# First-block gpsimd setup reordered: reciprocal roots interleaved with the normalised-row copies, buffer clearing moved to the vector engine, unused helpers removed

A Trainium2 kernel in raw Bass, reviewed for correctness before it was run.

## The reference

~~~python
import numpy as np
import jax
import jax.numpy as jnp
def _softmax(x, axis=-1):
    return jax.nn.softmax(x, axis=axis)
def _gelu(x):
    return jax.nn.gelu(x, approximate=True)
def _silu(x):
    return jax.nn.silu(x)
def _sigmoid(x):
    return jax.nn.sigmoid(x)
def _layernorm(x, axis=-1, eps=1e-05):
    m = jnp.mean(x, axis=axis, keepdims=True)
    v = jnp.var(x, axis=axis, keepdims=True)
    return (x - m) / jnp.sqrt(v + eps)
def _scatter_add(tgt, idx, src, axis=0):
    return tgt.at[idx].add(src)
def _segment_sum(src, seg, n):
    return jax.ops.segment_sum(src, seg, n)
kernel_name = 'mk_prb_d1_jaxref_r8_0198f3'
def setup_inputs(seed: int=0):
    np.random.seed(seed)
    _w = jnp.asarray
    def _L0_attn_setup():
        import jax, jax.numpy as jnp
        import numpy as np
        CHUNK = 64
        HEADS = 16
        def _chunk_mask(T, cs):
            idx = jnp.arange(T)
            blk = idx // cs * cs
            qb = blk[:, None]
            kb = blk[None, :]
            masked = (qb >= kb) & (idx[None, :] - idx[:, None] - 2 * (kb - qb) >= 1)
            return masked
        key = jax.random.key(seed)
        ks = jax.random.split(key, 6)
        B, T, C = (2, 256, 128)
        w = 0.02
        return {'x': jax.random.normal(ks[0], (B, T, C), jnp.float32), 'Wq': jax.random.normal(ks[1], (C, C), jnp.float32) * w, 'bq': jnp.zeros((C,), jnp.float32), 'Wk': jax.random.normal(ks[2], (C, C), jnp.float32) * w, 'bk': jnp.zeros((C,), jnp.float32), 'Wv': jax.random.normal(ks[3], (C, C), jnp.float32) * w, 'bv': jnp.zeros((C,), jnp.float32), 'Wo': jax.random.normal(ks[4], (C, C), jnp.float32) * w, 'bo': jnp.zeros((C,), jnp.float32), 'attn_scale': jnp.full((1,), 1.0 / np.sqrt(C // HEADS), jnp.float32)}
    _L0_attn_in = _L0_attn_setup()
    def _L0_ffn_setup():
        import jax, jax.numpy as jnp
        import numpy as np
        B, S = (4, 256)
        D_MODEL, D_FF, N_EXPERTS, TOP_K = (128, 512, 8, 2)
        T = B * S
        CAPACITY_FACTOR, MIN_CAP = (1.25, 4)
        CAP = max(int(CAPACITY_FACTOR * (T * TOP_K / N_EXPERTS)), MIN_CAP)
        key = jax.random.key(seed)
        ks = jax.random.split(key, 6)
        def w(k, shape, fan):
            return jax.random.normal(k, shape, jnp.float32) * fan ** (-0.5)
        return {'x': jax.random.normal(ks[0], (B, S, D_MODEL), jnp.float32), 'Wr': w(ks[1], (D_MODEL, N_EXPERTS), D_MODEL), 'W1': w(ks[2], (N_EXPERTS, D_MODEL, D_FF), D_MODEL), 'b1': jnp.zeros((N_EXPERTS, D_FF), jnp.float32), 'W2': w(ks[3], (N_EXPERTS, D_FF, D_MODEL), D_FF), 'b2': jnp.zeros((N_EXPERTS, D_MODEL), jnp.float32), 'fw1': w(ks[4], (D_MODEL, D_FF), D_MODEL), 'fb1': jnp.zeros((D_FF,), jnp.float32), 'fw2': w(ks[5], (D_FF, D_MODEL), D_FF), 'fb2': jnp.zeros((D_MODEL,), jnp.float32)}
    _L0_ffn_in = _L0_ffn_setup()
    _d = {'L0_attn_x': _L0_attn_in['x'], 'L0_attn_Wq': _L0_attn_in['Wq'], 'L0_attn_bq': _L0_attn_in['bq'], 'L0_attn_Wk': _L0_attn_in['Wk'], 'L0_attn_bk': _L0_attn_in['bk'], 'L0_attn_Wv': _L0_attn_in['Wv'], 'L0_attn_bv': _L0_attn_in['bv'], 'L0_attn_Wo': _L0_attn_in['Wo'], 'L0_attn_bo': _L0_attn_in['bo'], 'L0_attn_attn_scale': _L0_attn_in['attn_scale'], 'L0_ffn_Wr': _L0_ffn_in['Wr'], 'L0_ffn_W1': _L0_ffn_in['W1'], 'L0_ffn_b1': _L0_ffn_in['b1'], 'L0_ffn_W2': _L0_ffn_in['W2'], 'L0_ffn_b2': _L0_ffn_in['b2'], 'L0_ffn_fw1': _L0_ffn_in['fw1'], 'L0_ffn_fb1': _L0_ffn_in['fb1'], 'L0_ffn_fw2': _L0_ffn_in['fw2'], 'L0_ffn_fb2': _L0_ffn_in['fb2']}
    _x0 = _d['L0_attn_x']
    _d['L0_attn_x'] = jax.random.normal(jax.random.fold_in(jax.random.key(seed), 1), (8, 512, 128), dtype=_x0.dtype)
    del _x0
    return _d
def reference(L0_attn_x, L0_attn_Wq, L0_attn_bq, L0_attn_Wk, L0_attn_bk, L0_attn_Wv, L0_attn_bv, L0_attn_Wo, L0_attn_bo, L0_attn_attn_scale, L0_ffn_Wr, L0_ffn_W1, L0_ffn_b1, L0_ffn_W2, L0_ffn_b2, L0_ffn_fw1, L0_ffn_fb1, L0_ffn_fw2, L0_ffn_fb2):
    def _L0_attn_ref(x, Wq, bq, Wk, bk, Wv, bv, Wo, bo, attn_scale):
        import jax, jax.numpy as jnp
        import numpy as np
        CHUNK = 64
        HEADS = 16
        def _chunk_mask(T, cs):
            idx = jnp.arange(T)
            blk = idx // cs * cs
            qb = blk[:, None]
            kb = blk[None, :]
            masked = (qb >= kb) & (idx[None, :] - idx[:, None] - 2 * (kb - qb) >= 1)
            return masked
        B, T, C = x.shape
        H = HEADS
        D = C // H
        q = (x @ Wq.T + bq).reshape(B, T, H, D)
        k = (x @ Wk.T + bk).reshape(B, T, H, D)
        v = (x @ Wv.T + bv).reshape(B, T, H, D)
        scores = jnp.einsum('bqhd,bkhd->bhqk', q, k) * attn_scale[0]
        mask = _chunk_mask(T, CHUNK)
        scores = jnp.where(mask[None, None], -jnp.inf, scores)
        attn = jax.nn.softmax(scores, axis=-1)
        out = jnp.einsum('bhqk,bkhd->bqhd', attn, v).reshape(B, T, C)
        return out @ Wo.T + bo
    def _L0_ffn_ref(x, Wr, W1, b1, W2, b2, fw1, fb1, fw2, fb2):
        import jax, jax.numpy as jnp
        import numpy as np
        B, S = (4, 256)
        D_MODEL, D_FF, N_EXPERTS, TOP_K = (128, 512, 8, 2)
        T = B * S
        CAPACITY_FACTOR, MIN_CAP = (1.25, 4)
        CAP = max(int(CAPACITY_FACTOR * (T * TOP_K / N_EXPERTS)), MIN_CAP)
        Bx, Sx, D = x.shape
        Tn = Bx * Sx
        xf = x.reshape(Tn, D)
        logits = xf @ Wr
        probs = jax.nn.softmax(logits, axis=-1)
        scores, experts = jax.lax.top_k(probs, TOP_K)
        scores = scores / jnp.maximum(scores.sum(-1, keepdims=True), 1e-09)
        y_fb = jax.nn.gelu(xf @ fw1 + fb1, approximate=False) @ fw2 + fb2
        y = jnp.zeros_like(xf)
        fb_mask = jnp.zeros((Tn,), bool)
        for e in range(N_EXPERTS):
            assign = experts == e
            w_e = jnp.where(assign, scores, 0.0).sum(-1)
            eligible = assign.any(-1) & ~fb_mask
            rank = jnp.cumsum(eligible.astype(jnp.int32)) - 1
            keep = eligible & (rank < CAP)
            overflow = eligible & ~keep
            fb_mask = fb_mask | overflow
            y = jnp.where(overflow[:, None], y_fb, y)
            idx = jnp.nonzero(keep, size=CAP, fill_value=0)[0]
            valid = jnp.arange(CAP) < keep.sum()
            h = jax.nn.gelu(xf[idx] @ W1[e] + b1[e], approximate=False)
            y_e = h @ W2[e] + b2[e]
            y = y.at[idx].add(y_e * (w_e[idx] * valid)[:, None])
        return y.reshape(Bx, Sx, D)
    x = L0_attn_x
    xn = _layernorm(x, axis=-1)
    x = x + _L0_attn_ref(xn, L0_attn_Wq, L0_attn_bq, L0_attn_Wk, L0_attn_bk, L0_attn_Wv, L0_attn_bv, L0_attn_Wo, L0_attn_bo, L0_attn_attn_scale) + _L0_ffn_ref(xn, L0_ffn_Wr, L0_ffn_W1, L0_ffn_b1, L0_ffn_W2, L0_ffn_b2, L0_ffn_fw1, L0_ffn_fb1, L0_ffn_fw2, L0_ffn_fb2)
    return x
_drawn_inputs = setup_inputs
def setup_inputs(seed=0):
    import zlib
    import numpy as np
    out = dict(_drawn_inputs(seed))
    spreads = {'L0_attn_bq': (0.0, 0.8),
     'L0_attn_bk': (0.0, 2.0),
     'L0_attn_bv': (0.0, 0.449),
     'L0_attn_bo': (0.0, 0.1),
     'L0_ffn_b1': (0.0, 0.343),
     'L0_ffn_b2': (0.0, 0.281),
     'L0_ffn_fb1': (0.0, 0.1),
     'L0_ffn_fb2': (0.0, 0.1)}
    factors = {'L0_attn_Wq': 8.0, 'L0_attn_Wk': 8.0, 'L0_attn_Wv': 8.0, 'L0_attn_Wo': 3.034}
    for name, (base, spread) in spreads.items():
        noise = np.random.default_rng([zlib.crc32(name.encode()), seed]).standard_normal(out[name].shape)
        drawn = base * np.exp(spread * noise) if base else spread * noise
        out[name] = jnp.asarray(drawn.astype(out[name].dtype))
    for name, factor in factors.items():
        out[name] = (out[name] * factor).astype(out[name].dtype)
    return out
~~~

## The kernel before

This version passed the check below.

Parts that the change does not touch are left out, as marked.

~~~python
from contextlib import ExitStack
import concourse.bass as bass
from concourse import mybir
ALU = mybir.AluOpType
ACT = mybir.ActivationFunctionType
AX = mybir.AxisListType
F32 = mybir.dt.float32
BF16 = mybir.dt.bfloat16
I32 = mybir.dt.int32
P = 128
B, T = 8, 512
TOK = B * T
TPB = T // P
NT = TOK // P
H, D = 16, 8
G = 4
W = 32
CHUNK = 64
F = 512
FC = F // P
E, TOPK = 8, 2
CAP = max(int(1.25 * (1024 * TOPK / E)), 4)
SLOTS = E * CAP
ST = [(0, P), (P, P), (2 * P, CAP - 2 * P)]
NPARTS = 3
QROWS = 3 * 32
EPS = 1e-5
FAR = 1.0e6
HUGE = 3.0e38
MASKED = -1.0e30
SROWS = QROWS + 2
SLOT = 1024
UNIT = 1024
RING = 10
class Count:
    def __init__(self, sem, base=0):
        self.sem, self.base, self.n = sem, base, 0
    def inc(self, ins):
        self.n += 1
        ins.then_inc(self.sem, 1)
        return ins
    def wait(self, eng):
        eng.wait_ge(self.sem, self.base + self.n)
def moe_attention_kernel(nc, x, Wq, bq, Wk, bk, Wv, bv, Wo, bo, attn_scale,
                         Wr, W1, b1, W2, b2, fw1, fb1, fw2, fb2, out):
    qp_d = nc.dram_tensor("qp_d", (NPARTS, P, TOK), BF16, kind="Internal").ap()
    kp_d = nc.dram_tensor("kp_d", (NPARTS, P, TOK), BF16, kind="Internal").ap()
    xnT_d = nc.dram_tensor("xnT_d", (P, TOK), F32, kind="Internal").ap()
    xg_d = nc.dram_tensor("xg_d", (SLOTS, P), F32, kind="Internal").ap()
    sh_d = nc.dram_tensor("sh_d", (B + 2, P, P), BF16, kind="Internal").ap()
    y_d = nc.dram_tensor("y_d", (SLOTS, P), F32, kind="Internal").ap()
# ... lines 52 to 54 left out
    with ctx:
        def sb(name, shape, dt=F32, c=ctx):
            return c.enter_context(nc.sbuf_tensor(name, shape, dt))
        def banks(name, n, c, dt=F32):
            return c.enter_context(nc.psum_tensor(name, [P, n, 512], dt))
        def sem(name):
            return ctx.enter_context(nc.semaphore(name))
# ... lines 62 to 67 left out
        BC = [("b2", E * P), ("fb2", P), ("bv", P), ("bo", P)]
# ... lines 69 to 72 left out
        NBC = w0
        bc = sb("bc", [P, NBC])
        scale_s = sb("scale_s", [P, 1])
        NBR = E * FC + FC + 2
# ... lines 77 to 80 left out
        kT = sb("kT", [P, 2, H, T], BF16)
        v_s = sb("v_s", [P, 2, TPB, H, W])
        g1 = sb("g1", [P, 2, TOPK, TPB, P])
        xT2 = sb("xT2", [P, 2, T])
        c12 = ctx.enter_context(ExitStack())
        xn_all = sb("xn_all", [P, NT, P], c=c12)
        xT1 = sb("xT1", [P, 2, T], c=c12)
        fw1_s = sb("fw1_s", [P, F], c=c12)
        fw2_s = sb("fw2_s", [P, FC, P], c=c12)
        hide = sb("hide", [P, P], BF16, c=c12)
        ident_bf = sb("ident_bf", [P, P], BF16, c=c12)
        c1 = ExitStack()
        hfb = sb("hfb", [P, FC, T], c=c1)
        xn_s = sb("xn_s", [P, 2, TPB, P], c=c1)
        xnT = sb("xnT", [P, 2, T], c=c1)
        wr_s = sb("wr_s", [P, E], c=c1)
# ... lines 97 to 124 left out
        pl = banks("pl", 1, c1)
        ph = banks("ph", 2, c1)
        pw = banks("pw", 1, c1)
        py = banks("py", 1, c1)
        s_x = [sem(f"x_loaded{i}") for i in range(4)]
        s_wn = sem("wn_loaded")
# ... lines 131 to 135 left out
        s_c0 = sem("const_chain")
        s_c1 = sem("mask_chain")
        s_clr = sem("buffers_cleared")
        s_clq = sem("spare_rows_filled")
        b_w = sem("b_weights_loaded")
        b_c = sem("b_consts")
        b_ld = [sem(f"b_qk_loaded{i}") for i in range(2)]
        a_ld = [sem(f"qkx_loaded{i}") for i in range(2)]
# ... lines 144 to 149 left out
        s_rs = sem("rstd_ready")
        s_xn = sem("xn_ready")
        s_xnc = sem("xn_kept")
        s_tr = sem("xnT_in_psum")
        s_xnT = sem("xnT_ready")
        s_qk = sem("qk_in_psum")
        s_qs = sem("qs_ready")
        s_p1 = sem("part1_ready")
        s_r1 = sem("rem_ready")
        s_p2 = sem("part2_ready")
        s_p3 = sem("part3_ready")
        s_xst = [sem(f"xnT_stored{i}") for i in range(2)]
        s_xl = [sem(f"xnT_loaded{i}") for i in range(2)]
        s_st = [sem(f"parts_stored{i}") for i in range(2)]
        s_lg = sem("logits_in_psum")
        s_lc = sem("logits_copied")
        s_h = sem("h_in_psum")
        s_g = sem("gelu_done")
        s_y = sem("yfb_in_psum")
        s_yc = sem("yfb_copied")
        s_z = sem("shifted_logits")
        s_e = sem("exp_logits")
        s_el = sem("eligible_ready")
        s_rk = sem("rank_in_psum")
        s_ix = sem("slots_ready")
        s_sc = sem("rows_scattered")
        s_we = [sem(f"expert_loaded{i}") for i in range(2)]
        s_xt = sem("xgT_in_psum")
        s_xtc = sem("xgT_ready")
        s_h2 = sem("expert_h_in_psum")
        s_g2 = sem("expert_gelu_done")
        s_y2 = sem("expert_y_in_psum")
        s_y2c = sem("expert_y_ready")
        s_yst = sem("expert_y_stores_done")
        s_ys = [sem(f"expert_y_stored{i}") for i in range(2)]
        def bcast(name, n=P):
            return bc[:, bc_at[name]:bc_at[name] + n]
        def load_qk(sp, nb, slot, sem):
            for a in range(NPARTS):
                for c in range(NPARTS):
                    r = 32 * a + D * c
                    sp.dma_start(qT[r:r + D, slot, :, :],
                                 qp_d[a].rearrange("(h d) t -> d h t", d=D)[:, :, bass.ds(nb * T, T)]).then_inc(sem, 16)
                    sp.dma_start(kT[r:r + D, slot, :, :],
                                 kp_d[c].rearrange("(h d) t -> d h t", d=D)[:, :, bass.ds(nb * T, T)]).then_inc(sem, 16)
        def load_shifts(sp, n, k):
            sp.dma_start(qT[QROWS:SROWS, k, :, :],
                         sh_d.rearrange("b (a r) t -> (b a) (r t)", a=2)[bass.ds(2 * n, 2), :].rearrange("a (h t) -> a h t", h=H)).then_inc(a_ld[k], 16)
        def rank_bank(e):
            return (pl if e % 2 else pw)[:, 0, 0:NT]
        B1C, FB1C, BQC, BKC = 0, E * FC, E * FC + FC, E * FC + FC + 1
        NG1 = 3
        ROWS = [(c, min(512, NBC - c)) for c in range(0, NBC, 512)]
        def row_bank(c):
            return (py[:, 0, :], ph[:, 0, :], ph[:, 1, :])[c // 512]
        with c1, nc.Block() as block:
            @block.sync
            def _(sp):
                sp.sem_inc(s_st[0], 1)
                sp.sem_inc(s_st[1], 1)
                sp.sem_inc(s_xst[0], 1)
                sp.sem_inc(s_xst[1], 1)
                for c in range(4):
                    t0 = c * NT // 4
                    sp.dma_start(x_all[:, t0:t0 + NT // 4, :],
                                 x_rows[t0 * P:(t0 + NT // 4) * P, :].rearrange("(n p) c -> p n c", p=P)).then_inc(s_x[c], 16)
                    if c == 0:
                        for n, w in enumerate((Wq, Wk, Wv, Wo)):
                            sp.dma_start(wn[:, n, :], w).then_inc(s_wn, 16)
                        sp.dma_start(brows[0:E * FC, :], b1.rearrange("e (c p) -> (e c) p", p=P)).then_inc(s_rows, 16)
                        sp.dma_start(brows[FB1C:FB1C + FC, :], fb1.rearrange("(c p) -> c p", p=P)).then_inc(s_rows, 16)
                        sp.dma_start(brows[BQC:BQC + 1, :], bq.rearrange("(a p) -> a p", a=1)).then_inc(s_rows, 16)
                        sp.dma_start(brows[BKC:BKC + 1, :], bk.rearrange("(a p) -> a p", a=1)).then_inc(s_rows, 16)
                        sp.dma_start(scale_s[:, :],
                                     attn_scale.rearrange("(a p) -> a p", a=1).to_broadcast([P, 1])).then_inc(s_scl, 16)
                        sp.dma_start(wr_s[:, :], Wr).then_inc(s_wl, 16)
                sp.dma_start(bc[:, 0:E * P],
                             b2.rearrange("(a e) p -> a (e p)", a=1).to_broadcast([P, E * P])).then_inc(s_bcr, 16)
                for name, v in (("fb2", fb2), ("bv", bv), ("bo", bo)):
                    sp.dma_start(bc[:, bc_at[name]:bc_at[name] + P],
                                 v.rearrange("(a p) -> a p", a=1).to_broadcast([P, P])).then_inc(s_bcr, 16)
                sp.dma_start(fw1_s[:, :], fw1).then_inc(b_w, 16)
                sp.dma_start(fw2_s[:, :, :], fw2.rearrange("(c p) n -> p c n", p=P)).then_inc(b_w, 16)
                sp.wait_ge(s_zero, 1)
                for half in range(2):
                    sp.dma_start(xg_d.rearrange("(a p n) c -> a p (n c)", a=2, p=P)[half],
                                 g1[:, :, :, :, :].rearrange("p k a j c -> p (k a j c)")[:, 0:SLOTS // 2]).then_inc(s_xgz, 16)
                zeros = v_s[0:D, :, :, :, :].rearrange("p k j h w -> p (k j h w)").bitcast(BF16).rearrange("p (h t) -> p h t", t=T)
                sp.wait_ge(s_clr, 1)
                for buf in (qT, kT):
                    for a in range(NPARTS):
                        r = 32 * a + 3 * D
                        for k in range(2):
                            sp.dma_start(buf[r:r + D, k, :, :], zeros).then_inc(s_clq, 16)
                sp.wait_ge(s_const, 5)
                for k in range(2):
                    sp.dma_start(kT[QROWS:SROWS, k, :, :].rearrange("p h (a t) -> p (h a) t", t=P),
                                 ones_bf[0:2, :].unsqueeze(1).to_broadcast([2, H * T // P, P])).then_inc(s_clq, 16)
                with sp.Fori(0, B // 2) as i:
                    for k in range(2):
                        n = 2 * i + k
                        sp.wait_ge(s_xnT, n + 1)
                        sp.sem_inc(s_pass, 1)
                        sp.dma_start(xnT_d[:, bass.ds(n * T, T)], xnT[:, k, :]).then_inc(s_xst[k], 16)
                        sp.wait_ge(s_p3, 2 * n + 2)
                        sp.wait_ge(s_p2, 2 * n + 2)
                        sp.wait_ge(s_p1, 2 * n + 2)
                        sp.sem_inc(s_pass, 1)
                        for m, d in enumerate((qp_d, kp_d)):
                            sp.dma_start(d.rearrange("j p t -> p j t")[:, :, bass.ds(n * T, T)],
                                         parts[:, k, m, :, :]).then_inc(s_st[k], 16)
                for k in range(2):
                    sp.wait_ge(s_st[k], 32 * (B // 2) + 1)
                    sp.wait_ge(s_xst[k], 16 * (B // 2) + 1)
                for j in range(2):
                    sp.dma_start(xT1[:, j, :], xnT_d[:, 2 * j * T:(2 * j + 1) * T]).then_inc(s_xl[j], 16)
                sp.wait_ge(s_clq, 16 * (2 * NPARTS * 2 + 2))
                for slot in range(2):
                    load_qk(sp, B - 2 + slot, slot, b_ld[slot])
                for k in range(2):
                    sp.dma_start(xT2[:, k, :], xnT_d[:, k * T:(k + 1) * T]).then_inc(a_ld[k], 16)
                sp.wait_ge(s_xgz, 32)
            @block.gpsimd
            def _(pool):
                ch = Count(s_c0)
                pool.sem_inc(s_xnc, 1)
                ch.inc(pool.memset(ident[:, :], 0.0))
                ch.inc(pool.memset(after_bf[:, :], 0.0))
                ch.inc(pool.memset(keep_min[:, :], HUGE))
                pool.memset(g1[:, :, :, :, :], 0.0).then_inc(s_zero, 1)
                pool.memset(ones_bf[:, :], 1.0).then_inc(s_const, 1)
                pool.memset(ones_nt[:, :], 1.0).then_inc(s_const, 1)
                ch.wait(pool)
                pool.affine_select(out=ident[:, :], in_=ident[:, :], compare_op=ALU.not_equal, fill=1.0,
                                   base=0, pattern=[[-1, P]], channel_multiplier=1).then_inc(s_const, 1)
                pool.affine_select(out=after_bf[:, :], in_=after_bf[:, :], compare_op=ALU.is_ge, fill=-1.0,
                                   base=0, pattern=[[1, P]], channel_multiplier=-1).then_inc(s_const, 1)
                for lo, base, step, channel, fill in ((CHUNK, -CHUNK, 0, 1, 0.0), (CHUNK, CHUNK, 1, -1, 0.0),
                                                      (0, 0, 1, -1, 0.0), (0, CHUNK - 1, 0, -1, HUGE)):
                    half = keep_min[:, lo:lo + CHUNK]
                    ch.inc(pool.affine_select(out=half, in_=half, compare_op=ALU.is_ge, fill=fill, base=base,
                                              pattern=[[step, CHUNK]], channel_multiplier=channel))
                    ch.wait(pool)
                for e in range(E):
                    ins = pool.memset(w8[:, e:e + 1], float(E - e))
                ins.then_inc(s_const, 1)
                ch.inc(pool.memset(mhalf[:, :], -0.5))
                ch.wait(pool)
                for c in range(4):
                    pool.wait_ge(s_bs, 3 * c + 3)
                    tiles = slice(c * NT // 4, (c + 1) * NT // 4)
                    pool.tensor_tensor(rstd[:, tiles], vare[:, tiles], mhalf[:, tiles], ALU.pow).then_inc(s_rs, 1)
                pool.memset(v_s[:, :, :, :, :], 0.0).then_inc(s_clr, 1)
                with pool.Fori(0, B // 2) as i:
                    for k in range(2):
                        n = 2 * i + k
                        pool.wait_ge(s_xn, n + 1)
                        pool.tensor_copy(xn_all[:, bass.ds(n * TPB, TPB), :], xn_s[:, k, :, :]).then_inc(s_xnc, 1)
                ch = Count(s_c1)
                ch.inc(pool.memset(hide[:, :], 0.0))
                ch.inc(pool.memset(ident_bf[:, :], 0.0))
                ch.wait(pool)
                pool.affine_select(out=ident_bf[:, :], in_=ident_bf[:, :], compare_op=ALU.not_equal, fill=1.0,
                                   base=0, pattern=[[-1, P]], channel_multiplier=1).then_inc(b_c, 1)
                for lo, base, step, channel, fill in ((0, 0, -1, 1, MASKED), (0, CHUNK - 1, 0, -1, MASKED),
                                                      (CHUNK, -CHUNK, -1, 1, MASKED), (CHUNK, -CHUNK, 0, 1, 0.0)):
                    chunk = hide[:, lo:lo + CHUNK]
                    ch.inc(pool.affine_select(out=chunk, in_=chunk, compare_op=ALU.is_ge, fill=fill, base=base,
                                              pattern=[[step, CHUNK]], channel_multiplier=channel))
                    ch.wait(pool)
                pool.sem_inc(b_c, 1)
                pool.wait_ge(s_clq, 16 * (2 * NPARTS * 2 + 2))
                pool.memset(v_s[:, :, :, :, D:D + 1], 1.0).then_inc(s_clr, 1)
                pool.wait_ge(s_clr, 2)
                pool.wait_ge(s_xnc, B + 1)
            @block.vector
            def _(dve):
                dve.sem_inc(s_qs, 1)
                dve.sem_inc(s_lc, 1)
                dve.sem_inc(s_yc, 1)
                def layer_norm(n, k, ch):
                    if not isinstance(n, int) or n >= 2:
                        dve.wait_ge(s_tr, n)
                        dve.wait_ge(s_xnc, n)
                    for j in range(TPB):
                        ins = dve.tensor_scalar(xn_s[:, k, j, :],
                                                x_all[:, n * TPB + j, :] if isinstance(n, int)
                                                else x_all[:, bass.ds(n * TPB + j, 1), :].rearrange("p a c -> p (a c)"),
                                                mv[:, n * TPB + j, 0:1] if isinstance(n, int) else mv[:, bass.ds(n * TPB + j, 1), 0],
                                                rstd[:, n * TPB + j:n * TPB + j + 1] if isinstance(n, int)
                                                else rstd[:, bass.ds(n * TPB + j, 1)], ALU.subtract, ALU.mult)
                        ch.inc(ins)
                    ch.wait(dve)
                    dve.sem_inc(s_xn, 1)
                def statistics(c):
                    tiles = range(c * NT // 4, (c + 1) * NT // 4)
                    dve.wait_ge(s_x[c], 16)
                    for t in tiles:
                        ins = dve.bn_stats(stats[:, t, :], x_all[:, t, :])
                    ins.then_inc(s_bs, 1)
                    dve.wait_ge(s_bs, 3 * c + 1)
                    for t in tiles:
                        ins = dve.bn_aggr(mv[:, t, :], stats[:, t, :])
                    ins.then_inc(s_bs, 1)
                    dve.wait_ge(s_bs, 3 * c + 2)
                    dve.tensor_scalar(vare[:, tiles[0]:tiles[-1] + 1], mv[:, tiles[0]:tiles[-1] + 1, 1], EPS, None,
                                      ALU.add).then_inc(s_bs, 1)
                def batch(i, k, ch, last=False):
                    n = 2 * i + k
                    for m, col in ((0, BQC), (1, BKC)):
                        dve.wait_ge(s_qk, 2 * n + m + 1)
                        if m == 0:
                            dve.tensor_scalar(qs[:, m, :], pq[:, m, :], bT[:, col:col + 1], scale_s[:, :],
                                              ALU.add, ALU.mult).then_inc(s_qs, 1)
                        else:
                            dve.tensor_scalar(qs[:, m, :], pq[:, m, :], bT[:, col:col + 1], None,
                                              ALU.add).then_inc(s_qs, 1)
                    if k == 1 and not last:
                        dve.wait_ge(s_rs, i + 2)
                    if not last:
                        layer_norm(n + 1, (k + 1) % 2, ch)
                    for m in range(2):
                        dve.wait_ge(s_p1, 2 * n + m + 1)
                        dve.tensor_tensor(rem[:, m, :], qs[:, m, :], parts[:, k % 2, m, 0, :], ALU.subtract).then_inc(s_r1, 1)
                    dve.wait_ge(s_lg, n + 1)
                    dve.tensor_copy(logits[:, bass.ds(n * TPB, TPB), :],
                                    pl[:, 0, 0:TPB * E].rearrange("p (j e) -> p j e", e=E)).then_inc(s_lc, 1)
                    for m in range(2):
# ... lines 378 to 382 left out
                def fallback_out(f):
                    dve.wait_ge(s_y, f + 1)
                    dve.tensor_tensor(yfb_all[:, bass.ds((2 * f + 1) * TPB, TPB), :],
                                      py[:, 0, :].rearrange("p (j c) -> p j c", c=P),
                                      bcast("fb2").unsqueeze(1).to_broadcast([P, TPB, P]), ALU.add).then_inc(s_yc, 1)
                PER = 2 * TPB
                ch = Count(s_dv)
                statistics(0)
                dve.wait_ge(s_rs, 1)
# ... lines 392 to 395 left out
                dve.wait_ge(s_scl, 16)
                batch(0, 0, Count(s_dv, PER // 2))
                for c in range(2, 4):
                    statistics(c)
                dve.wait_ge(s_bcr, 16 * 4)
                with dve.Fori(0, B // 2 - 1) as i:
                    cl = Count(s_dv, PER + i * PER)
                    batch(i, 1, cl)
                    batch(i, 2, cl)
                    assert cl.n == PER
                batch(B // 2 - 1, 1, None, last=True)
                ch = Count(s_dv, PER * (B // 2))
                dve.wait_ge(s_lc, B + 1)
                dve.wait_ge(s_const, 5)
                def bc8(a):
                    return a.unsqueeze(2).to_broadcast([P, NT, E])
                mx, sm, p1, p2, fb, fbn, t1, t2 = (rsm[:, j, :] for j in range(8))
                w8b = w8[:, :].unsqueeze(1).to_broadcast([P, NT, E])
                def step(ins):
                    ch.inc(ins)
                    ch.wait(dve)
                ch.inc(dve.memset(fb, 0.0))
                step(dve.tensor_reduce(mx, logits[:, :, :], AX.X, ALU.max))
                dve.tensor_tensor(tmp[:, :, :], logits[:, :, :], bc8(mx), ALU.subtract).then_inc(s_z, 1)
# ... lines 420 to 436 left out
                step(dve.reciprocal(t1, t1))
                ch.inc(dve.tensor_tensor(p1, p1, t1, ALU.mult))
                ch.inc(dve.tensor_tensor(p2, p2, t1, ALU.mult))
                def slots_of(e):
                    ch.inc(dve.tensor_scalar(slotk[:, :, e], rank_bank(e), float(e * CAP - 1), None, ALU.add))
                for e in range(E):
                    a = e % 2
# ... lines 444 to 453 left out
                slots_of(E - 1)
                ch.inc(dve.tensor_scalar(fbn, fb, -1.0, 1.0, ALU.mult, ALU.add))
                step(dve.tensor_copy(wgt[:, 2, :], fb))
                both = ((0, p1, m1, tmp, t1), (1, p2, m2, tmp2, t2))
                for m, p, mask, prod, t in both:
                    ch.inc(dve.tensor_tensor(prod[:, :, :], slotk[:, :, :], mask[:, :, :], ALU.mult))
                ch.wait(dve)
                for m, p, mask, prod, t in both:
                    ch.inc(dve.tensor_reduce(t, prod[:, :, :], AX.X, ALU.add))
                    ch.inc(dve.tensor_tensor(wgt[:, m, :], p, fbn, ALU.mult))
                ch.wait(dve)
                for m, p, mask, prod, t in both:
                    ch.inc(dve.tensor_tensor(t, t, fbn, ALU.mult))
                ch.wait(dve)
                for m, p, mask, prod, t in both:
                    ch.inc(dve.scalar_tensor_tensor(out=t, in0=fb, scalar=FAR, in1=t, op0=ALU.mult, op1=ALU.add))
                ch.wait(dve)
                for m, p, mask, prod, t in both:
                    ch.inc(dve.tensor_copy(idx[:, m, :], t))
                ch.wait(dve)
                dve.sem_inc(s_ix, 1)
            @block.scalar
            def _(act):
# ... lines 477 to 485 left out
                def gelus(i, k, chunks):
                    for c in chunks if k == 1 else ():
                        act.wait_ge(s_h, FC * i + c + 1)
                        act.activation(hfb[:, c, :], ph[:, c % 2, :], ACT.Gelu,
                                       bias=bT[:, FB1C + c:FB1C + c + 1]).then_inc(s_g, 1)
                def batch(i, k, last=False):
# ... lines 492 to 504 left out
                batch(0, 0)
                with act.Fori(0, B // 2 - 1) as i:
                    for k in (1, 2):
                        batch(i, k)
# ... lines 509 to 512 left out
            def _(pe):
# ... lines 514 to 521 left out
                def fb_first(f, chunks):
                    for c in chunks:
                        if c >= 2:
                            pe.wait_ge(s_g, FC * f + c)
                        pe.matmul(ph[:, c % 2, :], fw1_s[:, c * P:(c + 1) * P], xnT[:, 1, :],
                                  start=True, stop=True).then_inc(s_h, 1)
                def fb_second(f, tiles):
# ... lines 529 to 531 left out
                    for t in tiles:
                        for c in range(FC):
                            mm = pe.matmul(py[:, 0, t * P:(t + 1) * P], hfb[:, c, t * P:(t + 1) * P],
                                           fw2_s[:, c, :], start=(c == 0), stop=(c == FC - 1))
                    if TPB - 1 in tiles:
                        mm.then_inc(s_y, 1)
                def transpose_xn(n, k):
                    pe.wait_ge(s_xn, n + 1)
                    for j in range(TPB):
                        mm = pe.transpose(pt[:, 0, j * P:(j + 1) * P], xn_s[:, k % 2, j, :], ident[:, :])
                    mm.then_inc(s_tr, 1)
                def batch(i, k, last=False):
# ... lines 544 to 567 left out
                pe.wait_ge(b_w, 32)
                with pe.Fori(0, B // 2 - 1) as i:
                    for k in (1, 2):
                        batch(i, k)
# ... lines 572 to 578 left out
        NS = H * 10 // 8
        HS = NS // 4
        TS = 17
# ... lines 582 to 584 left out
        def slot_bank(s):
            return 4 if s % 2 else 2 * (s // 2 % 2)
        cm = ExitStack()
        hT = sb("hT", [P, 2, FC, CAP], c=cm)
# ... lines 589 to 602 left out
        pm = banks("pm", 6, cm)
        ph = banks("ph2", 2, cm)
        py = ph[:, 0:1, :]
        p_turn = ph[:, 1, 0:CAP]
        p_shift = ph[:, 1, 0:P // 2].bitcast(BF16)
        b_i = sem("b_first_maxima_ready")
        b_s = sem("b_scores_in_psum")
# ... lines 610 to 619 left out
        def slot_pieces(s):
            out, at = [], 0
            for h in range(H):
                for qt in range(TPB):
                    done, n = 0, TPB - qt
                    while done < n:
                        g = at // 8
                        m = min(n - done, 4 - at % 4)
                        if g == s:
                            out.append((h, qt, qt + done, m, at % 8))
                        at += m
                        done += m
            return out
        with cm, nc.Block() as block:
            @block.sync
            def _(sp):
# ... lines 636 to 639 left out
                HB = B // 4
                with sp.Fori(1, HB) as i:
                    for k in range(2):
                        next_qk(2 * i + k, k)
                        sp.wait_ge(s_y, B // 2 - 1 + 2 * i + k)
                        sp.sem_inc(s_pass, 1)
                        sp.dma_start(xT1[:, k, :], xnT_d[:, bass.ds((4 * i + 2 * k) * T, T)]).then_inc(s_xl[k], 16)
                sp.wait_ge(s_sc, 16 * TOPK * NT)
                with sp.Fori(0, HB) as i:
                    for k in range(2):
                        next_qk(B // 2 + 2 * i + k, k)
                        for j in range(2):
                            e = 2 * (2 * i + k) + j
                            sp.wait_ge(s_y2, e + 1)
                            sp.sem_inc(s_pass, 1)
                            sp.dma_start(w1_s[:, j, :], W1.rearrange("e d f -> (e d) f")[bass.ds(e * P, P), :]).then_inc(s_we[j], 16)
                            sp.dma_start(w2_s[:, j, :, :],
                                         W2.rearrange("e f d -> (e f) d")[bass.ds(e * F, F), :].rearrange("(c p) n -> p c n", p=P)).then_inc(s_we[j], 16)
                            sp.dma_start(xg_s[:, j, 0:2, :],
                                         xg_d[bass.ds(e * CAP, 2 * P), :].rearrange("(s p) c -> p s c", p=P)).then_inc(s_we[j], 16)
                            sp.dma_start(xg_s[0:CAP - 2 * P, j, 2, :],
                                         xg_d[bass.ds(e * CAP + 2 * P, CAP - 2 * P), :]).then_inc(s_we[j], 16)
                sp.wait_ge(b_st[1], 16 * (B // 2) + 1)
                load_shifts(sp, 0, 0)
            @block.gpsimd
            def _(pool):
# ... lines 666 to 669 left out
                for t in range(NT):
                    for a in range(TOPK):
                        pool.indirect_dma_start(
                            out=xg_d[:, :], out_offset=bass.IndirectOffsetOnAxis(ap=idx[:, a, t:t + 1], axis=0),
                            in_=xn_all[:, t, :], in_offset=None,
                            bounds_check=SLOTS - 1, oob_is_err=False).then_inc(s_sc, 16)
                with pool.Fori(0, E // 2) as i:
                    for k in range(2):
                        e = 2 * i + k
                        pool.wait_ge(s_y2c, e + 2)
                        pool.dma_start(y_d[bass.ds(e * CAP, 2 * P), :].rearrange("(s p) c -> p s c", p=P),
                                       y_s[:, k, 0:2, :]).then_inc(s_ys[k], 16)
                        pool.dma_start(y_d[bass.ds(e * CAP + 2 * P, CAP - 2 * P), :],
                                       y_s[0:CAP - 2 * P, k, 2, :]).then_inc(s_ys[k], 16)
                        pool.wait_ge(s_ys[k], 32 * i + 32)
                        pool.sem_inc(s_yst, 1)
            @block.vector
            def _(dve):
# ... lines 688 to 747 left out
                def expert_out(e, j):
                    dve.wait_ge(s_y2, e + 3)
                    dve.wait_ge(s_yst, e + 1)
                    dve.tensor_tensor(y_s[:, j, 0:2, :], py[:, 0, 0:2 * P].rearrange("p (s c) -> p s c", c=P),
                                      bc[:, bass.ds(e * P, P)].unsqueeze(1).to_broadcast([P, 2, P]), ALU.add)
                    dve.tensor_tensor(y_s[0:CAP - 2 * P, j, 2, :], py[0:CAP - 2 * P, 0, 2 * P:3 * P],
                                      bc[0:CAP - 2 * P, bass.ds(e * P, P)], ALU.add).then_inc(s_y2c, 1)
                def fallback_out(n):
                    dve.wait_ge(s_y, B // 2 + n + 1)
                    dve.tensor_tensor(yfb_all[:, bass.ds(2 * n * TPB, TPB), :],
                                      py[:, 0, :].rearrange("p (j c) -> p j c", c=P),
                                      bcast("fb2").unsqueeze(1).to_broadcast([P, TPB, P]), ALU.add).then_inc(s_yc, 1)
                with dve.Fori(0, B // 4) as i:
# ... lines 761 to 771 left out
            def _(act):
# ... lines 773 to 777 left out
                def shift_rows(n, k, i):
                    act.wait_ge(b_t, n + 2)
                    act.activation(shT[:, k, :], p_shift, ACT.Copy).then_inc(b_tc, 1)
                    act.wait_ge(b_tc, n + 2)
                    act.dma_start(sh_d.rearrange("b r t -> (b r) t")[bass.ds((B + 1 - n - 2 * k) * P, P), :], shT[:, k, :]).then_inc(b_st[k], 16)
                def copy_odd(n, s):
                    act.wait_ge(b_s, 2 * NS + n * NS + s + 1)
# ... lines 785 to 787 left out
                def gelu(e, j, c):
                    act.wait_ge(s_h2, FC * e + c + 1)
                    act.activation(hT[:, j, c, :], ph[:, c % 2, 0:CAP], ACT.Gelu,
                                   bias=bT[:, bass.ds(B1C + e * FC + c, 1)]).then_inc(s_g2, 1)
                with act.Fori(0, B // 4) as i:
                    for k in range(2):
# ... lines 794 to 823 left out
            def _(pe):
                pe.sem_inc(b_s, 2 * NS)
                pe.sem_inc(b_t, 1)
                pe.sem_inc(s_y2, 2)
                pe.wait_ge(b_c, 2)
                def scores(n, k, s):
                    pe.wait_ge(b_cp if s % 2 else b_m, n * (NS // 2) + s // 2 + 1)
# ... lines 831 to 843 left out
                def transpose_shifts(n):
                    pe.wait_ge(b_sh, n + 2)
                    pe.wait_ge(b_tc, n + 1)
                    pe.transpose(p_shift, shift[:, :, :, :].rearrange("p a h q -> p (a h q)"),
                                 ident_bf[:, :]).then_inc(b_t, 1)
                def batch_maxima(n, k, i, between):
                    pe.wait_ge(b_ld[k], 16 * 18 * (i + 1))
# ... lines 851 to 959 left out
        NU = 5
        NGR = H // G
        UB = NU * NGR
        PRE = [(0, g) for g in range(NGR)]
        BODY = [(k, g) for k in (1, 2) for g in range(NGR)]
        LAST = [(1, g) for g in range(NGR)]
# ... lines 966 to 975 left out
        with c2, nc.Block() as block:
            @block.sync
            def _(sp):
                sp.wait_ge(b_st[0], 16 * (B // 2) + 17)
                load_shifts(sp, 1, 1)
                with sp.Fori(1, B // 2) as i:
                    for k in range(2):
# ... lines 983 to 988 left out
                        load_shifts(sp, n, k)
                        sp.dma_start(xT2[:, k, :], xnT_d[:, bass.ds(n * T, T)]).then_inc(a_ld[k], 16)
            @block.gpsimd
            def _(pool):
                pool.sem_inc(a_ost, 2)
                STEPS = 8
                def rest(i, k):
# ... lines 996 to 998 left out
                    def step(ins):
                        ch.inc(ins)
                        ch.wait(pool)
                    def wb(a):
                        return wgt[:, a, tiles].unsqueeze(2).to_broadcast([P, TPB, P])
# ... lines 1004 to 1052 left out
            def _(dve):
# ... lines 1054 to 1063 left out
                def hide_masked(un, u):
# ... lines 1065 to 1072 left out
                    else:
                        v = pb[:, r, :].rearrange("p (a c) -> p a c", a=4)[:, :, P:2 * P]
                        m = keep_min[:, :].unsqueeze(1).to_broadcast([P, 4, P])
                    dve.tensor_tensor(v, v, m, ALU.min).then_inc(a_m, 1)
                def evacuate(gg, g):
                    dve.wait_ge(a_pv, RING + (gg + 1) * NU)
# ... lines 1079 to 1127 left out
            def _(pe):
# ... lines 1129 to 1169 left out
                def transpose_out(i, k):
                    n = 2 * i + k
                    pe.wait_ge(a_oq, NGR * n + NGR + 1)
                    pe.wait_ge(a_vc, min(n + 2, B) if isinstance(n, int) else n + 2)
                    for j in range(TPB):
                        mm = pe.transpose(pv[:, 0, j * P:(j + 1) * P],
# ... lines 1176 to 1214 left out
_INS = ['L0_attn_x', 'L0_attn_Wq', 'L0_attn_bq', 'L0_attn_Wk', 'L0_attn_bk', 'L0_attn_Wv', 'L0_attn_bv',
        'L0_attn_Wo', 'L0_attn_bo', 'L0_attn_attn_scale', 'L0_ffn_Wr', 'L0_ffn_W1', 'L0_ffn_b1', 'L0_ffn_W2',
        'L0_ffn_b2', 'L0_ffn_fw1', 'L0_ffn_fb1', 'L0_ffn_fw2', 'L0_ffn_fb2']
_OUTS = [((B, T, P), 'float32')]
def kernel(**inputs):
# ... lines 1220 to 1225 left out
    for name in _INS:
        a = _np.ascontiguousarray(inputs[name])
        arrays[f"in_{name}_dram"] = a
        args.append(nc.dram_tensor(f"in_{name}_dram", a.shape, _mybir.dt.from_np(a.dtype), kind="ExternalInput").ap())
    for i, (shape, dtype) in enumerate(_OUTS):
        dt = _mybir.dt.from_np(_np.dtype(dtype))
        args.append(nc.dram_tensor(f"out_{i}_dram", shape, dt, kind="ExternalOutput").ap())
# ... lines 1233 to 1236 left out
~~~

## The change

The change shortens the gpsimd queue in the first block so that normalised rows are copied to `xn_all` as soon as they exist. `reciprocal_root` and `keep` become helpers, and the first two batches' copies are interleaved with the four root computations before a loop handles the rest. The large zero fill of `v_s` goes to the vector engine at the start, so the sync queue can fill the spare rows of `qT` and `kT` earlier. Constant building that the first block does not need leaves its gpsimd queue, and the unused `NG1`, `ROWS` and `row_bank` are dropped.

~~~diff
--- before.py
+++ after.py
@@ -197,12 +197,8 @@
                          sh_d.rearrange("b (a r) t -> (b a) (r t)", a=2)[bass.ds(2 * n, 2), :].rearrange("a (h t) -> a h t", h=H)).then_inc(a_ld[k], 16)
         def rank_bank(e):
             return (pl if e % 2 else pw)[:, 0, 0:NT]
         B1C, FB1C, BQC, BKC = 0, E * FC, E * FC + FC, E * FC + FC + 1
-        NG1 = 3
-        ROWS = [(c, min(512, NBC - c)) for c in range(0, NBC, 512)]
-        def row_bank(c):
-            return (py[:, 0, :], ph[:, 0, :], ph[:, 1, :])[c // 512]
         with c1, nc.Block() as block:
             @block.sync
             def _(sp):
                 sp.sem_inc(s_st[0], 1)
@@ -294,38 +290,33 @@
                     ins = pool.memset(w8[:, e:e + 1], float(E - e))
                 ins.then_inc(s_const, 1)
                 ch.inc(pool.memset(mhalf[:, :], -0.5))
                 ch.wait(pool)
-                for c in range(4):
+                def reciprocal_root(c):
                     pool.wait_ge(s_bs, 3 * c + 3)
                     tiles = slice(c * NT // 4, (c + 1) * NT // 4)
                     pool.tensor_tensor(rstd[:, tiles], vare[:, tiles], mhalf[:, tiles], ALU.pow).then_inc(s_rs, 1)
-                pool.memset(v_s[:, :, :, :, :], 0.0).then_inc(s_clr, 1)
-                with pool.Fori(0, B // 2) as i:
-                    for k in range(2):
-                        n = 2 * i + k
-                        pool.wait_ge(s_xn, n + 1)
-                        pool.tensor_copy(xn_all[:, bass.ds(n * TPB, TPB), :], xn_s[:, k, :, :]).then_inc(s_xnc, 1)
-                ch = Count(s_c1)
-                ch.inc(pool.memset(hide[:, :], 0.0))
-                ch.inc(pool.memset(ident_bf[:, :], 0.0))
-                ch.wait(pool)
-                pool.affine_select(out=ident_bf[:, :], in_=ident_bf[:, :], compare_op=ALU.not_equal, fill=1.0,
-                                   base=0, pattern=[[-1, P]], channel_multiplier=1).then_inc(b_c, 1)
-                for lo, base, step, channel, fill in ((0, 0, -1, 1, MASKED), (0, CHUNK - 1, 0, -1, MASKED),
-                                                      (CHUNK, -CHUNK, -1, 1, MASKED), (CHUNK, -CHUNK, 0, 1, 0.0)):
-                    chunk = hide[:, lo:lo + CHUNK]
-                    ch.inc(pool.affine_select(out=chunk, in_=chunk, compare_op=ALU.is_ge, fill=fill, base=base,
-                                              pattern=[[step, CHUNK]], channel_multiplier=channel))
-                    ch.wait(pool)
-                pool.sem_inc(b_c, 1)
+                def keep(i, k):
+                    n = 2 * i + k
+                    pool.wait_ge(s_xn, n + 1)
+                    pool.tensor_copy(xn_all[:, bass.ds(n * TPB, TPB), :], xn_s[:, k, :, :]).then_inc(s_xnc, 1)
+                reciprocal_root(0)
+                reciprocal_root(1)
+                keep(0, 0)
+                reciprocal_root(2)
+                keep(0, 1)
+                reciprocal_root(3)
+                with pool.Fori(1, B // 2) as i:
+                    for k in range(2):
+                        keep(i, k)
                 pool.wait_ge(s_clq, 16 * (2 * NPARTS * 2 + 2))
                 pool.memset(v_s[:, :, :, :, D:D + 1], 1.0).then_inc(s_clr, 1)
                 pool.wait_ge(s_clr, 2)
                 pool.wait_ge(s_xnc, B + 1)
             @block.vector
             def _(dve):
                 dve.sem_inc(s_qs, 1)
+                dve.memset(v_s[:, :, :, :, :], 0.0).then_inc(s_clr, 1)
                 dve.sem_inc(s_lc, 1)
                 dve.sem_inc(s_yc, 1)
                 def layer_norm(n, k, ch):
                     if not isinstance(n, int) or n >= 2:
~~~

## The check

The check is the build for the chip, then a run in the instruction-level simulator with its race detector on. The run must end, and the outputs must be finite and agree with the reference within bounds. The ways it can end:

A. it passes
B. a data race: two accesses to the same memory (SBUF, PSUM or DRAM) that nothing orders, a PSUM bank conflict among them
C. a semaphore race: a wait that different increments can meet, or an increment or clear that is not ordered with a wait and can change what the wait sees
D. deadlock or hang: instructions wait on each other for ever, whether the build finds the cycle, the simulator stops, or the run times out
E. NaN or inf turns up in an output or on the way
F. wrong values: finite, but they differ from the reference by more than the check allows
G. a read of memory that was never written or still holds another tile's data, or an access out of bounds
H. the build refuses the kernel: no space, an operand or instruction that the hardware rules do not allow, or a check of the builder such as low-precision accumulation
I. the chip stops the program with an error

## The review, before the run

**`s_clr` and `v_s`.** The zero fill is now `dve.memset(v_s[:, :, :, :, :], 0.0).then_inc(s_clr, 1)`. Sync waits `s_clr` 1 before it reads `zeros`, a view of `v_s`.

Gpsimd writes the ones column only after `pool.wait_ge(s_clq, 16 * (2 * NPARTS * 2 + 2))`, which is 224. Sync issues 12 zero fills and 2 ones fills, so 14 × 16 = 224. The second `s_clr` increment therefore follows the first through sync and the DMAs. The two writers of `v_s` are ordered, and `wait_ge(s_clr, 2)` has one meaning. Safe.

**`s_rs` and `s_bs`.** `reciprocal_root(c)` waits `3 * c + 3`, as before. The new order is root 0, root 1, keep 0, root 2, keep 1, root 3.
- Keep 0 needs `s_xn` ≥ 1, from `layer_norm(0)`, which needs only root 0.
- Root 2 needs `statistics(2)`, which follows `batch(0, 0)`. That batch runs `layer_norm(1)`, which for n < 2 waits on no keep.
- Keep 1 needs `s_xn` ≥ 2, which `batch(0, 0)` provides.
- Root 3 needs `statistics(3)`, which comes before the vector loop.

Root 1 needs `statistics(1)`. That must lie in the left-out lines before `batch(0, 0)`, since the later loop starts at 2. There is no cycle here.

**`s_xnc` and `xn_s`.** Gpsimd starts it at 1 and adds 2 static keeps plus 3 × 2 loop keeps, giving 9. That meets `pool.wait_ge(s_xnc, B + 1)`. `layer_norm(n)` waits `s_xnc` ≥ n, so keep n−2 is done before its half of `xn_s` is overwritten. `xn_all` gets batches 0 and 1 statically and 2 to 7 in `pool.Fori(1, B // 2)`, so all 32 tiles are written. `bass.ds` with plain integers is already used by `load_qk`.

**`rstd`.** Vector reads in `batch(i, 1)` follow `wait_ge(s_rs, i + 2)`. For i = 0 that covers tiles 8–15, written by root 1. Later roots write disjoint columns. Safe.

**Removed names.** `NG1`, `ROWS` and `row_bank` have no visible use. `bc` is filled by four broadcast DMAs and the vector engine waits `s_bcr` 64. A use in a left-out line would fail the build, which is a small remaining risk.

**`hide`, `ident_bf` and `b_c`.** This place deserves the least trust. The old gpsimd body zeroed both tensors and built the identity with `.then_inc(b_c, 1)`. It then cut the mask with four `affine_select` calls and ended with `pool.sem_inc(b_c, 1)`. Those were the only visible increments of `b_c`, two in all.

The new body goes from the keep loop straight to the `s_clq` wait, so none of these lines remain. Neither hunk adds them elsewhere. The second block's gpsimd body is not in the diff, and its four left-out opening lines belong to a version that already had both increments in block one.

The consumer is unchanged. In the second block PE runs three `sem_inc` calls and then `pe.wait_ge(b_c, 2)`. With `b_c` at 0 this wait can never be met. It comes before every score matmul, transpose and expert matmul of that block.

The pre-increments PE has already made (`b_s` 2·NS, `b_t` 1, `s_y2` 2) allow only a bounded amount of work elsewhere. Sync then stalls on waits such as `s_y` and later `s_y2`, and vector and scalar stall on PE results such as `b_s` and `s_y2`. The Trainium skill's page on debugging hangs lists an unsatisfiable set of semaphore waits as a usual cause of a kernel-level hang.

`ident_bf` and `hide` are also never written now. The visible reader of `ident_bf` is the PE transpose in `transpose_shifts`. It sits behind the `b_c` wait, so the uninitialised read is not reached and the stall comes first.

The first block should complete, so the failure is expected on PE at the start of the second block.

Chances: A 3%, B 2%, C 1%, D 85%, E 1%, F 1%, G 3%, H 4%, I 0%.

Forecast: D

## The result

The version deadlocked.

~~~text
DeadlockException: Deadlock detected!
simulate(): machine quiescent with 6 timeline(s) still parked — deadlock:
  core 0 I-1127: parked on SemWait { wait: SyncWait { sync_type: semaphore, id: 168, ant_name: Some("b_scores_in_psum"), wait_mode: sem_ge_imm, wait_value: Some(60), wait_reg: None }, receive_overhead_ns: 0 }
  core 0 I-1676: parked on SemWait { wait: SyncWait { sync_type: semaphore, id: 168, ant_name: Some("b_scores_in_psum"), wait_mode: sem_ge_reg, wait_value: None, wait_reg: Some("DVE_tmp_1673") }, receive_overhead_ns: 7 }
  core 0 I-2993: parked on SemWait { wait: SyncWait { sync_type: semaphore, id: 116, ant_name: Some("b_consts"), wait_mode: sem_ge_imm, wait_value: Some(2), wait_reg: None }, receive_overhead_ns: 12 }
  core 0 I-6531: parked on SemWait { wait: SyncWait { sync_type: semaphore, id: 163, ant_name: Some("expert_y_ready"), wait_mode: sem_ge_reg, wait_value: None, wait_reg: Some("Pool_tmp_1611") }, receive_overhead_ns: 8 }
  core 0 I-6537: parked on DeviceAcquire { device: Engine { engine: DVE, component: WAIT_STAGE }, role: OTHER, parts: DeviceParts { mask: 65535, mode: 0 } }
  core 0 I-6571: parked on SemWait { wait: SyncWait { sync_type: semaphore, id: 168, ant_name: Some("b_scores_in_psum"), wait_mode: sem_ge_reg, wait_value: None, wait_reg: Some("Activation_tmp_2392") }, receive_overhead_ns: 4 }
  The program has branches, so an instruction said to be still to come may never run.
  Core 0: PE is stuck at I-2993 (RegisterMove): b_consts (Sem116) is 0 and must be >= 2. Nothing found on this core adds to it.
  Core 0: DVE is stuck at I-1676 (TensorReduce, kernel.py:729): b_scores_in_psum (Sem168) is 40 and must be >= 41. PE I-3014 (Matmult, kernel.py:832) would add 1, but comes 9 instructions after I-2993, where PE is stuck; 79 more instructions would add to it.
  Core 0: ACT is stuck at I-6571 (FusedRegOps, just before kernel.py:777): b_scores_in_psum (Sem168) is 40 and must be >= 42. PE I-3014 (Matmult, kernel.py:832) would add 1, but comes 9 instructions after I-2993, where PE is stuck; 79 more instructions would add to it.
  Core 0: PL is stuck at I-6531 (FusedRegOps, just before kernel.py:671): expert_y_ready (Sem163) is 1 and must be >= 2. DVE I-2096 (TensorTensor, kernel.py:744) would add 1, but comes 177 instructions after I-1676, where DVE is stuck; 3 more instructions would add to it.
[cut]
~~~

## The repair

A later version passed the same check. Against the failing version:

~~~diff
--- before.py
+++ after.py
@@ -302,18 +302,31 @@
                 reciprocal_root(0)
                 reciprocal_root(1)
                 keep(0, 0)
                 reciprocal_root(2)
                 keep(0, 1)
                 reciprocal_root(3)
                 with pool.Fori(1, B // 2) as i:
                     for k in range(2):
                         keep(i, k)
+                ch = Count(s_c1)
+                ch.inc(pool.memset(hide[:, :], 0.0))
+                ch.inc(pool.memset(ident_bf[:, :], 0.0))
+                ch.wait(pool)
+                pool.affine_select(out=ident_bf[:, :], in_=ident_bf[:, :], compare_op=ALU.not_equal, fill=1.0,
+                                   base=0, pattern=[[-1, P]], channel_multiplier=1).then_inc(b_c, 1)
+                for lo, base, step, channel, fill in ((0, 0, -1, 1, MASKED), (0, CHUNK - 1, 0, -1, MASKED),
+                                                      (CHUNK, -CHUNK, -1, 1, MASKED), (CHUNK, -CHUNK, 0, 1, 0.0)):
+                    chunk = hide[:, lo:lo + CHUNK]
+                    ch.inc(pool.affine_select(out=chunk, in_=chunk, compare_op=ALU.is_ge, fill=fill, base=base,
+                                              pattern=[[step, CHUNK]], channel_multiplier=channel))
+                    ch.wait(pool)
+                pool.sem_inc(b_c, 1)
                 pool.wait_ge(s_clq, 16 * (2 * NPARTS * 2 + 2))
                 pool.memset(v_s[:, :, :, :, D:D + 1], 1.0).then_inc(s_clr, 1)
                 pool.wait_ge(s_clr, 2)
                 pool.wait_ge(s_xnc, B + 1)
             @block.vector
             def _(dve):
                 dve.sem_inc(s_qs, 1)
                 dve.memset(v_s[:, :, :, :, :], 0.0).then_inc(s_clr, 1)
                 dve.sem_inc(s_lc, 1)
~~~

## Why

**The fault**

The waiter is PE, near the start of the second block. After its three `sem_inc` calls it executes `pe.wait_ge(b_c, 2)`. This wait stands ahead of every score matmul, transpose and expert matmul that PE issues in that block.

The two increments it needs stood earlier in code order, in the first block's gpsimd body. They were `.then_inc(b_c, 1)` on the `affine_select` that builds `ident_bf`, and `pool.sem_inc(b_c, 1)` after the fourth selection on `hide`. Both lay between the copy loop and `pool.wait_ge(s_clq, 16 * (2 * NPARTS * 2 + 2))`.

The change rewrote that stretch. Its new text runs from the `keep` loop straight to the `s_clq` wait, so both increments are gone and nothing replaces them. This is not a cycle. PE waits for a count that no instruction raises.

The tool says so: "b_consts (Sem116) is 0 and must be >= 2. Nothing found on this core adds to it." It gives I-2993 as a RegisterMove. The semaphore and the value match the `b_c` wait.

**How the other engines stop**

- With `H` = 16, `NS` is 16 × 10 // 8 = 20, so `pe.sem_inc(b_s, 2 * NS)` gives 40. That is the value shown for `b_scores_in_psum`.
- DVE needs 41, the first count that a PE matmul would add. The tool places that matmul nine instructions after I-2993.
- ACT needs 42. That fits `copy_odd` with n = 0 and s = 1: 40 + 0 + 1 + 1.
- Gpsimd needs `expert_y_ready` at 2, which is `pool.wait_ge(s_y2c, e + 2)` with e = 0. The next increment comes from a DVE `TensorTensor` behind DVE's own stall.

All of these lie downstream of PE.

**The repair**

The repair puts the removed lines back, thirteen of them, after the new `keep` loop and before the `s_clq` wait. The two `b_c` increments remove the deadlock. The later version differs from the failing one only there, and it passed.

It cures the fault and does more than silence the check, because the memsets and `affine_select` calls also write `hide` and `ident_bf` again. The last `pool.sem_inc(b_c, 1)` follows `ch.wait(pool)`, so a count of 2 means that both tensors are finished. Adding 2 to `b_c` alone would release PE with both tensors unwritten. That variant was not run. A visible reader of `ident_bf`, the PE transpose in `transpose_shifts`, would then take unwritten memory.

**Lines with no part in it**

The interleaving of `reciprocal_root` with `keep`, the loop from 1, the zero fill of `v_s` on the vector engine, and the removal of `NG1`, `ROWS` and `row_bank` all stand in the version that passed.

**Not settled**

The printed output is cut. It does not name the engine of I-1127, which waits for `b_scores_in_psum` at 60. By elimination that is probably the sync engine. Neither run shows whether the reordering saves time.

## On a chip

The same harm would be expected on a chip: no instruction raises `b_c`, so PE would wait without end and the execution would time out. This rests on the code and on the Trainium skill's page on debugging hangs, which lists unsatisfiable semaphore waits as a kernel-level cause; no chip run is shown.

## The review in hindsight

The review was right. The deciding step was to take the removed lines as a list of effects and look for each one in the added lines: "Those were the only visible increments of `b_c`, two in all", set against the unchanged `pe.wait_ge(b_c, 2)`. It also ruled out the left-out second-block gpsimd lines as a new home, because the diff does not touch them. It placed the stall ahead of the visible unwritten read of `ident_bf`, which settled D over G; it named no reader of `hide`.

Its account of what stops afterwards was looser. It expected sync to stall on `s_y`, which no printed line shows. It did not name gpsimd's stall on `s_y2c`, which follows from the vector engine stopping. It did name `b_s` for the vector and scalar engines, and the run confirms that. None of this affects the forecast.

## What to carry to other kernels

When a change moves or rewrites a stretch of one engine's program, list every semaphore increment and every buffer write among the removed lines and find each again in the added ones. An increment whose only waiter sits in a later block is easy to lose, because the edited block still completes without it. When restoring such code, restore the writes along with the increments, since the count stands for the data.
